# A change to a kernel

A Trainium2 kernel in raw Bass. Each change is traced through the code before it is run; then its result is given, and at the end why.

## The inputs

The reference program's inputs, by name, type and shape:

~~~text
L0_attn_x: float32 [2, 1024, 512]
L0_attn_Wq: float32 [512, 512]
L0_attn_bq: float32 [512]
L0_attn_Bq: float32 [16, 512]
L0_attn_Aq: float32 [512, 16]
L0_attn_Wk: float32 [512, 512]
L0_attn_bk: float32 [512]
L0_attn_Bk: float32 [16, 512]
L0_attn_Ak: float32 [512, 16]
L0_attn_Wv: float32 [512, 512]
L0_attn_bv: float32 [512]
L0_attn_Bv: float32 [16, 512]
L0_attn_Av: float32 [512, 16]
L0_attn_Wo: float32 [512, 512]
L0_attn_bo: float32 [512]
L0_attn_Bo: float32 [16, 512]
L0_attn_Ao: float32 [512, 16]
L0_ffn_Wg: float32 [512, 8]
L0_ffn_W1: float32 [8, 512, 704]
L0_ffn_W3: float32 [8, 512, 704]
L0_ffn_W2: float32 [8, 704, 512]
L0_ffn_sw1: float32 [512, 704]
L0_ffn_sw3: float32 [512, 704]
L0_ffn_sw2: float32 [704, 512]
~~~

## The kernel

This version passes the check below. Parts that the changes do not touch are left out, as marked.

~~~python
from contextlib import ExitStack
import concourse.bass as bass
from concourse import mybir
F32 = mybir.dt.float32
FR = mybir.dt.float32r
BF16 = mybir.dt.bfloat16
U32 = mybir.dt.uint32
ACT = mybir.ActivationFunctionType
ALU = mybir.AluOpType
AX = mybir.AxisListType
P = 128
B, L, D = 2, 1024, 512
T = B * L
NT = T // P
DC = D // P
HEADS = 16
HD = D // HEADS
HG = P // HD
NG = HEADS // HG
RANK = 16
LORA = 8.0 / RANK
SCALE = float(HD) ** -0.5
HALF = 512
KC = L // P
E = 8
CAP = T // E
F = 704
# ... lines 28 to 34 stand in the diff
    def __init__(self, nc, start, end):
        self.nc, self.at, self.end = nc, start, end
    def __call__(self, name, shape, dt):
        size = mybir.dt.size(dt)
        for n in shape[1:]:
            size *= n
        t = self.nc.alloc_sbuf_tensor_at(name, shape, dt, offset=self.at)
        self.at += (size + 31) // 32 * 32
        assert self.at <= self.end, (name, self.at, self.end)
        return t
class Chain:
    def __init__(self, eng, sem, base=0):
        self.eng, self.sem, self.base, self.k = eng, sem, base, 0
    def __call__(self, ins):
        ins.then_inc(self.sem, 1)
# ... lines 50 to 69 left out
LAST_EVEN = ("m vl mm mlm mm om e mm m pmi "
             "- pm mpmqm ipm v mp p pp mmm q "
             "vivv p - rpi pnhq p vv - pz qpp "
             "p v")
LAST_ODD = ("- - - - - vle - pi - - "
            "oq pp ipvi i - qp p - pp n "
            "vv - pq p - - php vvp z pq "
            "pp lvve")
HALVES = 4 * NG
ZERO_HALVES = (2, 6)
SUMS = [7] * (HALVES - 3) + [6, 7, 6]
def adds(n):
    return sum(2 * (k - 1) for k in SUMS[:n])
def lates(n):
    return sum(KC - k for k in SUMS[:n])
# ... lines 85 to 90 stand in the diff
PRO_PROJ = [(1, 0), (1, 1), (0, 0), (0, 1), (1, 0), (1, 1), (0, 0)]
def half_order(slot, last):
    if last and slot:
        text = (LAST_FIRST, LAST_EVEN, LAST_ODD)[slot - 1]
    else:
        text = ODD if slot % 2 else EVEN
    return [() if word == "-" else tuple(word) for word in text.split()]
def half_uses(slot, last):
    odd = slot % 2
    if last and slot:
        uses = smax_uses(1, EARLY[1]) + smax_uses(2, 0, LAST_EARLY) if slot == 1 else smax_uses(1, LAST_EARLY)
    else:
        uses = smax_uses(1, EARLY[odd]) + smax_uses(2, 0, EARLY[1 - odd])
    order = []
    for work in half_order(slot, last):
        for w in work:
            if w == "m":
                order.append(uses.pop(0))
            elif w == "r":
# ... lines 110 to 122 left out
        before = len(PRO_USES) if self.first else n_uses(h + 3, last and h > 0)
        self.before = before
# ... lines 125 to 154 left out
def emit(nc, ctx, x, W, bias, bo, Bm, Am, Wg, W1, W3, W2, sw1, sw3, sw2, out):
    sems = {}
    def sem(name):
        if name not in sems:
            sems[name] = ctx.enter_context(nc.semaphore(name))
        return sems[name]
    bank = [ctx.enter_context(nc.psum_tensor(f"bank{i}", [P, 512], F32))[:] for i in range(8)]
    work, score_bank = bank[0:WORK], bank[WORK:WORK + SCORE]
    pj, ov, dn = bank[5:8]
    wt_d = nc.dram_tensor("wt_d", [4, 2, P, DC, D], F32).ap()
    v_d = nc.dram_tensor("v_d", [T, D], F32).ap()
    attn_d = nc.dram_tensor("attn_d", [2, D, T], F32).ap()
    xd_d = nc.dram_tensor("xd_d", [E * CAP, D], F32).ap()
    gate_d = nc.dram_tensor("gate_d", [E * CAP, 1], F32).ap()
    oe_d = nc.dram_tensor("oe_d", [E * CAP, D], F32).ap()
# ... lines 170 to 175 left out
    ident = keep("ident", [P, P], F32)
    ones32 = keep("ones32", [P, HD], F32)
    zeros = keep("zeros", [P, D // 8], F32)
# ... lines 179 to 183 left out
    plane = [[att(f"plane_{m}{s}", [P, L], FR) for s in ("hi", "lo")] for m in "qk"]
    Wsl = att("Wsl", [P, 2, 2, DC, P], FR)
    V = [att(f"V{i}", [P, KC, P], F32) for i in range(2)]
    small_at = att.at
    bcol = att("bcol", [P, 2], F32)
# ... lines 189 to 195 left out
    Ks.append(att("Ks1", [P, HG, L], FR))
    prob = [att(f"prob{i}", [P, HG, HALF], F32) for i in range(RING)]
    sum_at = att.at - RING * HG * HALF * 4
    psum = att("psum", [P, HG, HALF], F32)
    stp = Arena(nc, overlay, att.at)
    w_raw = [stp(f"w_raw{i}", [P, DC, D], F32) for i in range(2)]
    xin = [stp(f"xin{i}", [P, D], F32) for i in range(4)]
    fresh = Arena(nc, small_at - V_BYTES * 2, small_at)
    xin += [fresh(f"xin{i}", [P, D], F32) for i in range(4, 8)]
    w_stage = [[stp(f"w_stage{i}{s}", [P, D], FR) for s in ("hi", "lo")] for i in range(2)]
    wv = [stp(f"wv{s}", [P, DC, D], FR) for s in ("hi", "lo")]
    bv_bc = stp("bv_bc", [P, D], F32)
    v_sb = [stp(f"v_sb{i}", [P, D], F32) for i in range(2)]
    bs = stp("bs", [P, 4, D], FR)
    as_ = stp("as_", [P, 4, D], FR)
# ... lines 211 to 217 stand in the diff
    freed = early.at
    at = [[early(f"at{i}{s}", [P, DC, P], FR) for s in ("hi", "lo")] for i in range(4)]
    wo = [early(f"wo{s}", [P, DC, D], FR) for s in ("hi", "lo")]
    xr = [early(f"xr{i}", [P, D], F32) for i in range(4)]
    early_end = early.at
    bo_bc = early("bo_bc", [P, D], F32)
    wg_raw = early("wg_raw", [P, DC, E], F32)
    st6 = early("st6", [P, NT, 6], F32)
    mv = early("mv", [P, NT, 2], F32)
    ln_v, ln_s, ln_r, ln_t, ln_scale, ln_shift = (early(f"ln_{n}", [P, NT], F32) for n in ("v", "s", "r", "t", "scale", "shift"))
    mid = Arena(nc, small_at - V_BYTES, overlay)
    raw2 = [mid(f"raw2_{i}", [P, D], F32) for i in range(2)]
    r3 = {n: mid(f"r3_{n}", [P, NT, E], F32) for n in ("lg", "d", "ex", "c", "oh", "s0", "s1", "io")}
    r2 = {n: mid(f"r2_{n}", [P, NT], F32) for n in ("mx", "sm", "gate", "em", "ps", "keep", "flat", "t")}
    tri = mid("tri", [P, P], BF16)
# ... lines 233 to 237 left out
    ln2_v, ln2_s, ln2_r, ln2_t, ln2_scale, ln2_shift = (mid(f"ln2_{n}", [P, NT], F32) for n in ("v", "s", "r", "t", "scale", "shift"))
    gate_sb = mid("gate_sb", [P, E * CAP // P], F32)
    wide = Arena(nc, overlay, sum_at)
    rows_b = wide("rows_b", [P, NT // 2, D], F32)
# ... lines 242 to 245 left out
    xdi = [late(f"xdi{i}", [P, D], F32) for i in range(2)]
    late_at = late.at
    w13 += [[late(f"w13_{c}{s}", [P, 2 if c < FC - 1 else 1, DC, P], FR) for s in ("hi", "lo")] for c in (4, 5)]
    gate = Arena(nc, late_at, late.at)
    wgp = [gate(f"wgp{s}", [P, DC, P], FR) for s in ("hi", "lo")]
    lgT = gate("lgT", [E, T], F32)
    ffn = Arena(nc, freed, early_end)
    w2 = [ffn(f"w2{s}", [P, FC, D], FR) for s in ("hi", "lo")]
    sa = [ffn(f"sa{i}", [P, 512], F32) for i in range(2)]
    hid = [[ffn(f"hid{i}{s}", [P, 512], FR) for s in ("hi", "lo")] for i in range(2)]
    oe_sb = [ffn(f"oe_sb{i}", [P, D], F32) for i in range(2)]
    last_hid = xdi[0][:].bitcast(FR)
    block = ctx.enter_context(nc.Block())
    def score_at(v, i):
        if v.n == HALVES - 1:
            return (score_bank + work)[i % (SCORE + WORK)]
        return score_bank[i % SCORE]
    def f32(ap):
# ... lines 264 to 269 stand in the diff
        k = (n - 1) * DC + dc
        return (k % 4, k // 4) if n < 3 else (k % 2, 2 + (k - 2 * DC) // 2)
    def x1_bank(t):
        return bank[(2, 3, 5)[t % 3]]
    def o_bank(t):
        return pj if t < NT // 2 else bank[(0, 1, 4)[t % 3]]
    def cols(i, j):
        return bass.ds(i * 512 + j * P, P)
    def slot_cols(k, j):
        return slice(k * CAP + j * P, k * CAP + (j + 1) * P)
    def up_cols(wd, c):
        return wd.rearrange("(c p) h -> p c h", p=P)[:, :, c * P:min((c + 1) * P, F)]
    @block.sync
    def _(sp):
# ... lines 284 to 290 stand in the diff
        def load_w(n):
# ... lines 292 to 299 stand in the diff
        def store_w(n):
            for dc in range(DC):
                i, _ = staged(n, dc)
# ... lines 303 to 326 stand in the diff
            dst, parts = ((Qs[b], (0, 1, 0)), (Ks[b], (0, 0, 1)))[m]
            for hh in (2 * pair, 2 * pair + 1):
                for r, s in enumerate(parts):
                    sp.dma_start(f32(dst[32 * r:32 * r + 32, hh, :]),
                                 f32(plane[m][s][32 * hh:32 * hh + 32, :])).then_inc(sem(f"{'qk'[m]}_stack_{pair}"), 16)
        def put_mrow(b, hf, need):
            sp.wait_ge(sem("wk_done"), need)
            for hh in range(HG):
                sp.dma_start(f32(Qs[b][96:97, hh, hf * HALF:(hf + 1) * HALF]),
                             f32(mrow[4 * hh:4 * hh + 4, :])).then_inc(sem("mrow_ld"), 16)
        def next_mrow(v):
            if ("mrow",) in v.uses:
                put_mrow((v.slot + 1) % 4 // 2, 1 - v.hf, value(v.number(v.find(("mrow",)) + 1)))
        def stack_unit(b, k_need, q_need, v=None):
            sp.wait_ge(sem("pj_done"), k_need)
            stack(b, 1, 0)
            sp.wait_ge(sem("pj_done"), q_need)
            stack(b, 0, 0)
            if v is not None:
# ... lines 346 to 355 stand in the diff
            sp.wait_ge(sem(f"v_st{i}"), 16 * NT // 4)
        sp.wait_ge(sem("x_t"), NT)
        load_v(0, 0)
        store_w(3)
        put_mrow(0, 0, PRO_USES.index(("mrow",)) + 1)
        def half(v):
            if v.proj and v.slot % 2 == 0:
                stack_unit(1 - v.b, value(v.projected()), value(v.projected(1)), v)
                c, used = value(v.g * P + (v.h // 4 * P + v.b * P)), value(v.halves(KC))
                if v.first:
                    for i in range(2):
                        sp.wait_ge(sem(f"v_st{i}"), 16 * NT // 2)
                else:
                    sp.wait_ge(sem("pv_done"), used)
                load_v(1 - v.b, c)
            elif v.proj and v.slot == 1:
                c, need = value((v.g + 1) * P), value(v.projected())
                sp.wait_ge(sem("pj_done"), need)
                load_slot(c)
# ... lines 375 to 394 left out
        def clear(i):
# ... lines 396 to 399 left out
            sp.dma_start(xd_d.rearrange("(p n) (a b) -> p (n a) b", p=P, a=8)[:, i * n * 8:(i + 1) * n * 8, :],
                         zeros[:].unsqueeze(1).to_broadcast([P, n * 8, D // 8])).then_inc(sem("xd_zero"), 16)
        def load_wo():
            for m in "qk":
                for pair in range(HG // 2):
                    sp.wait_ge(sem(f"{m}_stack_{pair}"), 2 * NG * 96)
            for i in range(2):
                sp.wait_ge(sem(f"w_st{i}"), 32 * 4)
            for s in range(2):
                sp.dma_start(f32(wo[s][:]), wt_d[3, s]).then_inc(sem("wo_ld"), 16)
# ... lines 410 to 412 left out
        def load_bo(v):
            sp.wait_ge(sem("pv_done"), v.halves(KC))
            sp.dma_start(bo_bc[:], bo.rearrange("(o d) -> o d", o=1).to_broadcast([P, D])).then_inc(sem("bo_ld"), 16)
# ... lines 416 to 428 left out
        def store(v):
# ... lines 430 to 432 left out
            for s, part in enumerate((f32(attn_hi[:]), attn_sb[hf][:])):
                sp.dma_start(attn_d[s][bass.ds(r, P), b * L + hf * HALF:b * L + (hf + 1) * HALF],
# ... lines 435 to 470 left out
        def load_slots(e):
            for j in range(2):
# ... lines 473 to 476 left out
                sp.dma_start(xdi[j][:], xd_d[bass.ds(r, P), :]).then_inc(sem(f"xd_ld{j}"), 16)
        def expert_weights(e):
            return [w[bass.ds(e, 1)].rearrange("o a b -> (o a) b") for w in (W1, W3, W2)]
# ... lines 480 to 497 left out
            if t < 14:
                sp.wait_ge(sem("out_rdy"), t + 1)
            else:
                sp.wait_ge(sem("out_rdy_v"), t - 13)
            sp.dma_start(out_rows[t * P:(t + 1) * P, :], rows(t)).then_inc(sem("out_st"), 16)
        sp.wait_ge(sem("out_st"), 16 * NT)
    @block.gpsimd
    def _(po):
        po.memset(ident[:], 0.0).then_inc(sem("blank"), 1)
        po.memset(ones32[:], 1.0).then_inc(sem("const"), 1)
        po.memset(zeros[:], 0.0).then_inc(sem("zeros"), 1)
        po.wait_ge(sem("blank"), 1)
        po.affine_select(out=ident[:], in_=ident[:], compare_op=ALU.not_equal, fill=1.0, base=0,
                         pattern=[[-1, P]], channel_multiplier=1).then_inc(sem("const"), 1)
# ... lines 512 to 522 stand in the diff
        t = V_FIRST
        for w in "".join(PRO_ORDER.split()):
            if w == "a":
                store_v(t)
                t += 1
        for i in range(2):
            po.wait_ge(sem(f"w_st{i}"), 32 * 4)
        po.memset(f32(Ks[1][96:97, :, :]), 1.0).then_inc(sem("ks_ones"), 1)
        po.wait_ge(sem("ks_ones"), 2)
        def sums(n):
            if n:
                po.wait_ge(sem("den_done"), n)
            for kc in range(1, SUMS[n]):
                for p in range(2):
                    pr = slice(2 * p, 2 * p + 2)
# ... lines 538 to 563 left out
        po.affine_select(out=tri[:], in_=tri[:], compare_op=ALU.is_ge, fill=0.0, base=0,
                         pattern=[[1, P]], channel_multiplier=-1).then_inc(sem("rt_const"), 1)
# ... lines 566 to 570 left out
        for t in range(NT):
            po.indirect_dma_start(out=xd_d, out_offset=bass.IndirectOffsetOnAxis(ap=sidx[:, t:t + 1], axis=0),
# ... lines 573 to 575 left out
        for t in range(NT):
            po.indirect_dma_start(out=gate_d, out_offset=bass.IndirectOffsetOnAxis(ap=sidx[:, t:t + 1], axis=0),
                                  in_=r2["gate"][:, t:t + 1], in_offset=None, bounds_check=E * CAP - 1,
                                  oob_is_err=False).then_inc(sem("gate_put"), 16)
        def store_oe(e):
            for i in range(2):
                po.wait_ge(sem("oe_rdy"), e * 2 + (i + 3))
                po.dma_start(oe_d[bass.ds(e * CAP + i * P, P), :], oe_sb[i][:]).then_inc(sem(f"oe_st{i}"), 16)
# ... lines 584 to 588 left out
        for t in range(NT):
            po.indirect_dma_start(out=rows(t), out_offset=None, in_=oe_d,
                                  in_offset=bass.IndirectOffsetOnAxis(ap=sidx[:, t:t + 1], axis=0),
                                  bounds_check=E * CAP - 1, oob_is_err=False,
                                  compute_op=ALU.add).then_inc(sem(f"all_added{t}"), 16)
    @block.tensor
    def _(pe):
        def split3(dst, lhs, rhs):
            for dc in range(DC):
                for k, (a, b) in enumerate(SPLIT):
                    mm = nc.tensor.matmul(dst, lhs(a, dc), rhs(b, dc), start=dc == 0 and k == 0,
                                          stop=dc == DC - 1 and k == 2)
            return mm
        def turn(dst, src):
            for c in range(DC):
                mm = nc.tensor.transpose(dst[:, c * P:(c + 1) * P], src[:, c * P:(c + 1) * P], ident[:])
# ... lines 605 to 615 stand in the diff
            pe.wait_ge(sem("b_lo"), n + 1)
            pe.wait_ge(sem(f"w_ld{n % 2}"), 16 * (n // 2 + 1))
            for dc in range(start, stop):
                k = n * DC + dc
                dst = w_bank(k)
                if k >= 2:
                    pe.wait_ge(sem("w_lo"), k - 1)
                for oc in range(DC):
                    nc.tensor.matmul(dst[:, oc * P:(oc + 1) * P], w_raw[n % 2][:, oc, dc * P:(dc + 1) * P],
                                     ident[:], start=oc == 0, stop=False, is_transpose=True)
                mm = nc.tensor.matmul(dst, bs[0:RSTACK, m, dc * P:(dc + 1) * P], as_[0:RSTACK, m, :],
                                      start=False, stop=True)
                mm.then_inc(sem("w_mm"), 1)
# ... lines 629 to 634 stand in the diff
        def make_v(t, quarters=range(DC)):
# ... lines 636 to 641 stand in the diff
                for k, (a, p) in enumerate(SPLIT):
                    mm = nc.tensor.matmul(bank[6 + t % 2], xT[a][:, dc, t * P:(t + 1) * P], wv[p][:, dc, :],
# ... lines 644 to 659 stand in the diff
                if n is not None:
                    pe.wait_ge(sem("pj_done"), n)
            cols = slice(b * L + ph * HALF, b * L + (ph + 1) * HALF)
            for dc in quarters:
                for k, (a, p) in enumerate(SPLIT):
                    mm = nc.tensor.matmul(pj, Wsl[:, m, a, dc, :], xT[p][:, dc, cols], start=dc == 0 and k == 0,
                                          stop=dc == DC - 1 and k == 2)
            if DC - 1 in quarters:
                mm.then_inc(sem("pj_full"), 1)
        def use(j, kind, slot, nm_need):
            dst = work[j % WORK]
            if kind[0] == "smax":
                _, ahead, hh, qt, part = kind
                b, hf = (slot + ahead) % 4 // 2, (slot + ahead) % 2
                q0 = hf * HALF + qt * P
                mm = nc.tensor.matmul(dst, Qs[b][0:96, hh, q0:q0 + P], Ks[b][0:96, hh, part * 512:part * 512 + 512],
                                      start=True, stop=True)
            else:
                pe.wait_ge(sem("nm_rdy"), nm_need)
                mm = nc.tensor.transpose(dst[0:16, 0:P], nm[:], ident[:])
            mm.then_inc(sem("wk_full"), 1)
        for n, (m, ph) in enumerate(PRO_PROJ[:4]):
# ... lines 682 to 684 left out
            turn_x(8 + 2 * n, 10 + 2 * n)
            if n:
                make_v(7 + n)
        pe.wait_ge(sem("x_lo"), NT)
        n, piece, part, dc = 0, 0, 0, 0
        for w in "".join(PRO_ORDER.split()):
# ... lines 691 to 699 left out
            elif w == "v":
                make_v(V_FIRST + part // DC, (part % DC,))
                part += 1
            elif w == "p":
# ... lines 704 to 706 left out
            elif w == "w":
                weights(3, dc, dc + 1)
                dc += 1
        pe.wait_ge(sem("ks_ones"), 1)
        pe.wait_ge(sem("w_lo"), 4 * DC)
        pe.wait_ge(sem("v_done"), NT)
        def score(v, i):
# ... lines 714 to 717 left out
            elif i >= SCORE:
                pe.wait_ge(sem("wk_done"), v.number(0))
            elif not v.first:
# ... lines 721 to 725 left out
        def values(v, kc):
# ... lines 727 to 732 left out
            for hh in range(HG):
                mm = nc.tensor.matmul(ov[hh * HD:(hh + 1) * HD, :], V[b][:, kc % KC, hh * HD:(hh + 1) * HD],
# ... lines 735 to 757 left out
        def project(t, quarters=range(DC)):
            if 0 in quarters:
# ... lines 760 to 763 left out
                elif t < NT // 2:
                    pe.wait_ge(sem("y_done"), t)
                elif t >= NT // 2 + 3:
# ... lines 767 to 775 left out
        def half(v):
            pe.wait_ge(sem("mrow_ld"), v.halves(64, 64))
            if v.n == 2:
                pe.wait_ge(sem("ks_ones"), 2)
            j, piece, kc = 0, 0, -1
            for i in range(HG * KC):
                score(v, i)
                for w in v.order[i]:
# ... lines 784 to 787 left out
                    elif w == "l" and not v.first:
                        late_sum(*late.pop(0))
                    elif w == "e" and not v.first:
                        early_sum(early.pop(0))
                    elif w == "p" and v.proj:
# ... lines 793 to 796 left out
                    elif w == "p" and v.last and v.slot >= 2:
                        project(4 * (v.slot - 2) + piece // DC, (piece % DC,))
                        piece += 1
                    elif w in "mr":
# ... lines 801 to 820 left out
        def logits(i):
# ... lines 822 to 824 left out
            elif i == 0:
                pe.wait_ge(sem("at_done"), 4 * NG + 1)
            split3(bank[6 + i % 2], lambda a, dc: wgp[a][:, dc, :],
                   lambda p, dc: xT[p][:, dc, i * 512:(i + 1) * 512]).then_inc(sem("lg_full"), 1)
        def up_half(c, half, width, rhs):
            return split3(bank[2 * (c % 2) + half][:, 0:width], lambda a, dc: w13[c][a][:, half, dc, :], rhs)
# ... lines 831 to 837 left out
        def down_tiles(c, tiles, last=False):
            products = SPLIT if c < FC - 1 else ((0, 0), (0, 1))
            for i in tiles:
                for k, (a, p) in enumerate(products):
                    lhs = last_hid if last else hid[c % 2][a][:]
                    mm = nc.tensor.matmul(bank[4 + i], lhs[:, i * P:(i + 1) * P], w2[p][:, c, :],
# ... lines 844 to 874 left out
        for t in range(NT):
            mm = nc.tensor.transpose(bank[6][:, t * E:(t + 1) * E], lgT[:, t * P:(t + 1) * P], ident[0:E, 0:E])
# ... lines 877 to 881 left out
        nc.tensor.matmul(bank[7][:, 0:P], tri[:], choices, start=True, stop=True)
        nc.tensor.matmul(bank[7][:, P:2 * P], allone[:], choices, start=True, stop=True).then_inc(sem("rt_mm"), 1)
# ... lines 884 to 898 left out
        turn_slots(0, bank[0:2])
# ... lines 900 to 906 left out
        def expert(e, k, first=False, last=False):
            q, sets = e * FC + 2 * FC, e * FC + FC
            for c in range(1, FC):
# ... lines 910 to 914 left out
                if c == 3 and not last:
                    pe.wait_ge(sem("xd_lo"), e * 2 + 2)
                    turn_slots(e + 1, bank[6:8])
# ... lines 918 to 943 left out
                down(c - 1, q3, again, 512)
        down(FC - 3, q3, again, 512)
        pe.wait_ge(sem("conv2"), again + FC)
        pe.wait_ge(sem("hid_lo"), q3 + (FC + 1))
        down_tiles(FC - 2, (0, 1))
        pe.wait_ge(sem("hid_lo"), q3 + (FC + 2))
        for i in (0, 1):
            down_tiles(FC - 1, (i,), last=True).then_inc(sem("last_full"), 1)
        for i in (2, 3):
            down_tiles(FC - 2, (i,))
            down_tiles(FC - 1, (i,), last=True).then_inc(sem("last_full"), 1)
    @block.scalar
    def _(ac):
        ACTV = nc.scalar.activation
        ac.sem_inc(sem("oe_rdy"), 2)
# ... lines 959 to 969 stand in the diff
            for dc in range(start, stop):
                i, before = staged(n, dc)
                ac.wait_ge(sem("w_mm"), n * DC + dc + 1)
                if n and before:
                    ac.wait_ge(sem(f"w_st{i}"), 32 * before)
                ACTV(w_stage[i][0][:] if n else wv[0][:, dc, :], w_bank(n * DC + dc),
                     ACT.Identity).then_inc(sem("w_hi"), 1)
        def turned_x(start, stop):
            for t in range(start, stop):
# ... lines 979 to 994 stand in the diff
            if stack_need is not None:
                for pair in range(HG // 2):
                    ac.wait_ge(sem(f"{'qk'[m]}_stack_{pair}"), stack_need)
            ACTV(plane[m][0][:, ph * HALF:(ph + 1) * HALF], pj, ACT.Identity,
                 bias=bcol[:, m:m + 1]).then_inc(sem("pl_hi"), 1)
        for n, (m, ph) in enumerate(PRO_PROJ[:4]):
            plane_hi(m, ph, n + 1, 48, None)
            turned_x(8 + 2 * n, 10 + 2 * n)
        i, dc = 4, 0
        for w in "".join(PRO_ORDER.split()):
            if w == "q":
                plane_hi(*PRO_PROJ[i], i + 1, 48, 96)
                i += 1
            elif w == "s":
                weights(3, dc, dc + 1)
                dc += 1
        for i in range(2):
            ac.wait_ge(sem(f"w_st{i}"), 32 * 4)
            ac.wait_ge(sem(f"v_st{i}"), 16 * NT // 2)
        def half(v):
            done = 0
            for kc in range(KC):
# ... lines 1017 to 1023 left out
                for hh in range(HG):
                    i = HG * kc + hh
                    ac.wait_ge(sem("st_full"), v.halves(HG * KC, i + 1))
                    ACTV(prob[kc % RING][:, hh, :], score_at(v, i), ACT.Exp, scale=SCALE).then_inc(sem("exp_done"), 1)
                    for w in v.order[i]:
                        if w == "o" and not v.first:
                            take_ov(v)
                        elif w == "h" and not v.first:
                            split_hi(v)
                        elif w == "q" and v.proj:
# ... lines 1034 to 1037 left out
        def take_ov(v):
# ... lines 1039 to 1041 left out
            ACTV(attn_sb[hf][:], ov, ACT.Copy).then_inc(sem("ov_read"), 1)
        def split_hi(v):
# ... lines 1044 to 1046 left out
            ACTV(attn_hi[:], dn, ACT.Identity).then_inc(sem("attn_hi"), 1)
        def root(k, start, stop):
            ac.wait_ge(sem("ln_var"), k)
            ACTV(ln_s[:, start:stop], ln_v[:, start:stop], ACT.Sqrt).then_inc(sem("ln_root"), 1)
        def x1(k, start, stop):
            ac.wait_ge(sem("ln_shift"), k)
            for t in range(start, stop):
                ACTV(rows(t), rows(t), ACT.Identity, scale=ln_scale[:, t:t + 1],
                     bias=ln_shift[:, t:t + 1]).then_inc(sem("x1_rdy"), 1)
# ... lines 1056 to 1062 left out
        def wgp_split():
            ac.wait_ge(sem("wgp_zero"), 2)
            ac.wait_ge(sem("wg_ld"), 16)
            ACTV(wgp[0][:, :, 0:E], wg_raw[:], ACT.Identity).then_inc(sem("wgp_hi"), 1)
# ... lines 1067 to 1069 left out
        def take_logits(i):
            ac.wait_ge(sem("lg_full"), i + 1)
            ACTV(lgT[:, i * 512:(i + 1) * 512], bank[6 + i % 2][0:E, :], ACT.Copy).then_inc(sem("lg_ev"), 1)
        def conv(kind, c, sets, need):
            if kind == 13:
# ... lines 1075 to 1077 left out
                ACTV(w13[c][0][:], raw13[c % 2][:, 0:1 + (c < FC - 1)], ACT.Identity).then_inc(sem("conv13_hi"), 1)
            else:
# ... lines 1080 to 1082 left out
                ACTV(w2[0][:, c], raw2[c % 2][:], ACT.Identity).then_inc(sem("conv2_hi"), 1)
        def step(c, q, width, last=False):
# ... lines 1085 to 1087 left out
            ACTV(sa[r][p0:P, 0:width], bank[2 * r][0:P - p0, 0:width], ACT.Silu).then_inc(sem("sa_rdy"), 1)
# ... lines 1089 to 1091 left out
            ACTV((last_hid if last else hid[r][0][:])[p0:P, 0:width], sa[r][p0:P, 0:width], ACT.Identity).then_inc(sem("hid_hi"), 1)
# ... lines 1093 to 1103 left out
        def slots_hi(e, k, banks):
            for j in range(2):
                ac.wait_ge(sem("xd_t"), e * 2 + (j + 1))
                ACTV(xT[0][:, :, slot_cols(k, j)], banks[j].rearrange("p (c n) -> p c n", c=DC),
# ... lines 1108 to 1128 left out
        ACTV(r3["ex"][:], r3["d"][:], ACT.Exp).then_inc(sem("rt_ex"), 1)
# ... lines 1130 to 1135 left out
        def take_oe(after):
            ac.wait_ge(sem("used2"), after * FC + (2 * FC + 2))
            for i in range(2):
                if not (isinstance(after, int) and after == 1):
                    ac.wait_ge(sem(f"oe_st{i}"), after * 16 - 16)
                ACTV(oe_sb[i][:], bank[4 + i], ACT.Copy,
                     scale=gate_sb[:, bass.ds(after * 2 - 2 + i, 1)]).then_inc(sem("oe_rdy"), 1)
        def expert(e, k, first=False, last=False):
            steps(e * FC + 2 * FC, CAP, (e + 1, e * FC + FC), (e + 2, e * FC + 2 * FC), between=None if first else e,
                  slots=None if last else (e + 1, 1 - k, bank[6:8]))
        steps(FC, 512, None, (1, FC), turned_after=FC - 1, slots=(0, 0, bank[0:2]))
# ... lines 1147 to 1155 left out
        def normalised(start, stop):
            for t in range(start, stop):
                ACTV(rows(t), rows(t), ACT.Identity, scale=ln2_scale[:, t:t + 1],
                     bias=ln2_shift[:, t:t + 1]).then_inc(sem("out_rdy"), 1)
        def root2(k, start, stop):
            ac.wait_ge(sem("ln_var"), k)
            ACTV(ln2_s[:, start:stop], ln2_v[:, start:stop], ACT.Sqrt).then_inc(sem("ln_root"), 1)
# ... lines 1163 to 1166 left out
                ac.wait_ge(sem("ln_shift"), 4)
                normalised(0, 4)
        normalised(4, 12)
        root2(5, 12, NT)
        ac.wait_ge(sem("ln_shift"), 5)
        normalised(12, 14)
    @block.vector
    def _(ve):
        TT, TS, RED = nc.vector.tensor_tensor, nc.vector.tensor_scalar, nc.vector.tensor_reduce
        ve.sem_inc(sem("at_done"), 1)
        ve.sem_inc(sem("h_done"), 2)
        ve.sem_inc(sem("hid_lo"), 2)
        for i in range(2):
            ve.sem_inc(sem(f"at_st{i}"), 32)
        def turned(i, j, src, hi, lo):
# ... lines 1182 to 1192 stand in the diff
        def weights(n, start=0, stop=DC):
            for dc in range(start, stop):
                i, before = staged(n, dc)
                hi, lo = (w_stage[i][s][:] if n else wv[s][:, dc, :] for s in range(2))
                ve.wait_ge(sem("w_hi"), n * DC + dc + 1)
                if n and before:
                    ve.wait_ge(sem(f"w_st{i}"), 32 * before)
                TT(lo, w_bank(n * DC + dc), f32(hi), ALU.subtract).then_inc(sem("w_lo"), 1)
        def turned_x(start, stop):
            for t in range(start, stop):
                turned(t // 4, t % 4, bank[t % 4], "x_hi", "x_lo")
        def make_v(t):
            ve.wait_ge(sem("v_mm"), t + 1)
# ... lines 1206 to 1225 stand in the diff
            nc.vector.scalar_tensor_tensor(out=plane[m][1][:, part], in0=pj, scalar=bcol[:, m:m + 1],
                                           in1=f32(plane[m][0][:, part]), op0=ALU.add,
                                           op1=ALU.subtract).then_inc(sem("pj_done"), 1)
        def use(kind, j, n, hf, stack_need):
            src = work[j % WORK]
            ve.wait_ge(sem("wk_full"), n)
            if kind[0] == "smax":
                _, ahead, hh, qt, part = kind
                ins = RED(mx[(hf + ahead) % 2][:, 4 * hh + qt, part:part + 1], src, AX.X, ALU.max)
            else:
                if stack_need is not None:
                    ve.wait_ge(sem("mrow_ld"), stack_need)
                ins = nc.vector.tensor_copy(mrow[:], src[0:16, 0:P])
            ins.then_inc(sem("wk_done"), 1)
            if kind == LAST_SMAX:
                ve.wait_ge(sem("wk_done"), n)
                RED(nm[:], mx[1 - hf][:], AX.X, ALU.max, negate=True).then_inc(sem("nm_rdy"), 1)
        for n, (m, ph) in enumerate(PRO_PROJ[:4]):
            plane_lo(m, ph, n + 1)
            turned_x(8 + 2 * n, 10 + 2 * n)
            if n:
                make_v(7 + n)
        n, i, t, dc = 0, 4, V_FIRST, 0
        for w in "".join(PRO_ORDER.split()):
# ... lines 1250 to 1252 left out
            elif w == "a":
                make_v(t)
                t += 1
            elif w == "q":
                plane_lo(*PRO_PROJ[i], i + 1)
                i += 1
            elif w == "s":
                weights(3, dc, dc + 1)
                dc += 1
        def half(v):
            j, done, quarter = 0, 0, 0
            for i in range(HG * KC):
                for w in v.order[i]:
# ... lines 1266 to 1268 left out
                    elif w == "q" and v.proj:
# ... lines 1270 to 1272 left out
                    elif w == "i" and not v.first:
                        invert(v, quarter, quarter + 1)
                        quarter += 1
                    elif w == "n" and not v.first:
                        norm_out(v)
                    elif w == "z" and not v.first:
                        split_lo(v)
                    elif w == "q" and v.last and v.slot >= 2:
# ... lines 1281 to 1288 left out
        def norm_out(v):
# ... lines 1290 to 1292 left out
            TT(dn, attn_sb[hf][:], dn, ALU.mult).then_inc(sem("norm_done"), 1)
        def split_lo(v):
            ve.wait_ge(sem("attn_hi"), v.n)
            TT(attn_sb[1 - v.hf][:].bitcast(FR), dn, f32(attn_hi[:]), ALU.subtract).then_inc(sem("at_done"), 1)
# ... lines 1297 to 1314 left out
        def scales(k, start, stop):
            r, tt, v, scale = (x[:, start:stop] for x in (ln_r, ln_t, ln_v, ln_scale))
            ve.wait_ge(sem("ln_root"), k)
            link(nc.vector.reciprocal(r, ln_s[:, start:stop]))
            link(TT(tt, r, r, ALU.mult))
            link(TT(tt, tt, v, ALU.mult))
            link(TS(tt, tt, -0.5, 1.5, ALU.mult, ALU.add))
            link(TT(scale, r, tt, ALU.mult))
            nc.vector.scalar_tensor_tensor(out=ln_shift[:, start:stop], in0=mv[:, start:stop, 0], scalar=-1.0, in1=scale,
                                           op0=ALU.mult, op1=ALU.mult).then_inc(sem("ln_shift"), 1)
# ... lines 1325 to 1334 left out
        def conv(kind, c, sets):
            if kind == 13:
                ve.wait_ge(sem("conv13_hi"), sets * FC + (c + 1))
                TT(w13[c][1][:], raw13[c % 2][:, 0:1 + (c < FC - 1)], f32(w13[c][0][:]), ALU.subtract).then_inc(sem("conv13"), 1)
            else:
                ve.wait_ge(sem("conv2_hi"), sets * FC + (c + 1))
                p0 = tail(c)
                TT(w2[1][p0:P, c], raw2[c % 2][p0:P, :], f32(w2[0][p0:P, c]), ALU.subtract).then_inc(sem("conv2"), 1)
        def step(c, q, width, last=False):
            r, p0 = c % 2, tail(c)
            gated = bank[2 * r + 1] if c < FC - 1 else bank[2 * r]
            ve.wait_ge(sem("sa_rdy"), q + (c + 1))
            TT(sa[r][p0:P, 0:width], gated[p0:P, 0:width], sa[r][p0:P, 0:width], ALU.mult).then_inc(sem("h_done"), 1)
# ... lines 1348 to 1350 left out
            TT(rest, sa[r][p0:P, 0:width], f32(high[p0:P, 0:width]),
               ALU.subtract).then_inc(sem("hid_lo"), 1)
# ... lines 1353 to 1357 left out
        TT(wgp[1][:, :, 0:E], wg_raw[:], f32(wgp[0][:, :, 0:E]), ALU.subtract).then_inc(sem("wgp_lo"), 1)
# ... lines 1359 to 1374 left out
        def over_e(t):
            return t[:].unsqueeze(2).to_broadcast([P, NT, E])
# ... lines 1377 to 1380 left out
        nc.vector.tensor_copy(r3["lg"][:], by_t(bank[6])).then_inc(sem("lg_read"), 1)
        ve.wait_ge(sem("lg_read"), 1)
        link(RED(r2["mx"][:], r3["lg"][:], AX.X, ALU.max))
        TT(r3["d"][:], r3["lg"][:], over_e(r2["mx"]), ALU.subtract).then_inc(sem("rt_d"), 1)
        ve.wait_ge(sem("rt_d"), 1)
        ve.wait_ge(sem("iota"), 1)
        link(nc.vector.scalar_tensor_tensor(out=r3["c"][:], in0=r3["d"][:], scalar=0.0, in1=r3["io"][:],
                                            op0=ALU.is_equal, op1=ALU.mult))
# ... lines 1389 to 1396 left out
        link(nc.vector.tensor_copy(r3["s0"][:, 1:NT, :], by_t(bank[7], 1)[:, 0:NT - 1, :]))
# ... lines 1398 to 1402 left out
        TT(r3["c"][:], by_t(bank[7]), r3[a][:], ALU.add).then_inc(sem("pos_rdy"), 1)
        ve.wait_ge(sem("pos_rdy"), 1)
        link(TT(r3["c"][:], r3["c"][:], r3["oh"][:], ALU.mult))
        link(RED(r2["ps"][:], r3["c"][:], AX.X, ALU.add))
        link(TS(r2["keep"][:], r2["ps"][:], float(CAP), None, ALU.is_le))
        link(nc.vector.scalar_tensor_tensor(out=r2["flat"][:], in0=r2["em"][:], scalar=float(CAP), in1=r2["ps"][:],
                                            op0=ALU.mult, op1=ALU.add))
        link(TS(r2["t"][:], r2["keep"][:], -2.0 * E * CAP, 3.0 * E * CAP - 1.0, ALU.mult, ALU.add))
        link(TT(r2["t"][:], r2["t"][:], r2["flat"][:], ALU.add))
        nc.vector.tensor_copy(sidx[:], r2["t"][:]).then_inc(sem("routed"), 1)
        def slots_lo(e, k, banks):
            for j in range(2):
                ve.wait_ge(sem("xd_hi"), e * 2 + (j + 1))
                part = slot_cols(k, j)
                TT(xT[1][:, :, part], banks[j].rearrange("p (c n) -> p c n", c=DC), f32(xT[0][:, :, part]),
                   ALU.subtract).then_inc(sem("xd_lo"), 1)
# ... lines 1419 to 1427 left out
        def add_shared(i, q):
            ve.wait_ge(sem("used2"), q + (FC + 2))
            ve.wait_ge(sem(f"scat{i}"), 16 * 4)
            for j in range(4):
# ... lines 1432 to 1434 left out
                TT(rows(t), bank[4 + j], rows(t), ALU.add).then_inc(sem("acc_done"), 1)
# ... lines 1436 to 1441 left out
        steps(FC, 512, None, 1, slots=(0, 0, bank[0:2]), turned_after=FC - 1)
        add_shared(1, FC)
        def expert(e, k, last=False):
            steps(e * FC + 2 * FC, CAP, e + 1, e + 2, slots=None if last else (e + 1, 1 - k, bank[6:8]))
# ... lines 1446 to 1464 left out
        def scales2(k, start, stop):
            r, tt, v, scale = (x[:, start:stop] for x in (ln2_r, ln2_t, ln2_v, ln2_scale))
            ve.wait_ge(sem("ln_root"), k)
            link(nc.vector.reciprocal(r, ln2_s[:, start:stop]))
            link(TT(tt, r, r, ALU.mult))
            link(TT(tt, tt, v, ALU.mult))
            link(TS(tt, tt, -0.5, 1.5, ALU.mult, ALU.add))
            link(TT(scale, r, tt, ALU.mult))
            nc.vector.scalar_tensor_tensor(out=ln2_shift[:, start:stop], in0=mv2[:, start:stop, 0], scalar=-1.0, in1=scale,
                                           op0=ALU.mult, op1=ALU.mult).then_inc(sem("ln_shift"), 1)
# ... lines 1475 to 1482 left out
        for t in range(12, NT):
# ... lines 1484 to 1486 left out
            TT(rows(t), bank[t - 8], rows(t), ALU.add).then_inc(sem("acc_done"), 1)
# ... lines 1488 to 1491 left out
        for t in (14, 15):
            TS(rows(t), rows(t), ln2_scale[:, t:t + 1], ln2_shift[:, t:t + 1], ALU.mult,
# ... lines 1494 to 1496 left out
_OUTS = [((B, L, D), "float32")]
def build(nc, args):
# ... lines 1499 to 1501 left out
    with ExitStack() as ctx:
        emit(nc, ctx, by_name["L0_attn_x"], per["W"], per["b"][:3], per["b"][3], per["B"], per["A"], *ff, by_name["out"])
# ... lines 1504 to 1520 left out
~~~

## The check

Each version is built for the chip and then run in the instruction-level simulator with its race detector on. The run must end, and the outputs must be finite and agree with the reference within bounds. A version can fail by a data race, a semaphore race, a deadlock, NaN or inf, wrong values, a read of memory that it has not written, or a refusal by the build. The simulator fills memory that was never written with NaN and refuses most reads of bytes that still belong to an earlier tile. The race detector takes semaphore waits and drains, with what follows from them, as order. Queue order serves between TensorE's matmuls and transposes, except in the row-tile case below; on another engine it does not order a compute instruction's write after an earlier compute instruction's read, whatever the distance. It also counts as data races, when nothing orders them, two engines on one PSUM bank and 32-partition quadrant, reads included; two matmuls from different row tiles of one tiling mode into one bank and quadrant; and two Pool instructions in which different Q7 cores both read or both write the same 16 partitions, the cores being counted from each operand's start partition. A wait on an engine's compute instruction covers its earlier compute instructions. Most reads of SBUF or PSUM bytes last written under another tensor's name are refused, padding included.

## Change 1, to the kernel above

~~~diff
--- before.py
+++ after.py
@@ -28,7 +28,7 @@
 FC = 6
 FTAIL = F - 5 * P
 EPS = 1e-5
-W_ORDER = (2, 0, 1, 3)
+W_ORDER = (2, 1, 0, 3)
 RSTACK = 80
 SPLIT = ((0, 0), (0, 1), (1, 0))
 class Arena:
@@ -85,6 +85,7 @@
 LAST_SMAX = smax_uses(1)[-1]
 PRO_USES = smax_uses(1) + smax_uses(2, 0, 4) + [("mrow",)] + smax_uses(2, 4, EARLY[0])
 V_FIRST = 11
+FIRST_ORDER = "AAAAB xx WWWW B V x WW V x WW B V x WW V x WW V x B V x V V".replace(" ", "")
 PROJECTED = 7 + 4 * (2 * NG - 2)
 PRO_ORDER = ("vvvv a vm vm vm vm a wm pm pmm pm pm s vm vmm q vm vm a wm vm s vmm vm "
              "vm a pm pmm pm pm wm mm s q vm vm vmm vm a wm m s r pmm pmm pmm pmm q")
@@ -211,7 +212,8 @@
     spare = Arena(nc, small_at - V_BYTES * 2 - 2 * DC * DC * P * 2 - 4 * L * 4, small_at)
     w_stage += [[spare(f"w_stage{i}{s}", [P, D], FR) for s in ("hi", "lo")] for i in (2, 3)]
     raw = Arena(nc, region, small_at)
-    lora_a = raw("lora_a", [P, DC, 4, 2 * RANK], F32)
+    lora_c = raw("lora_c", [P, 4, DC, RANK], F32)
+    lora_a = raw("lora_a", [P, 4, DC, 3, 2 * RANK], F32)
     lora_b = raw("lora_b", [P, 4, D], F32)
     early = Arena(nc, region, small_at - V_BYTES)
     rows_a = early("rows_a", [P, NT // 2, D], F32)
@@ -264,6 +266,8 @@
         return ap.bitcast(F32)
     def rows(t):
         return (rows_a if t < NT // 2 else rows_b)[:, t % (NT // 2)]
+    def a_bank(n):
+        return bank[(7, 6, 3, 2)[n]]
     def w_bank(k):
         return bank[(4 if k < 3 * DC else WORK) + k % 2]
     def staged(n, dc):
@@ -284,7 +288,7 @@
         def value(e):
             return e if isinstance(e, int) else sp.snap(e)
         for m in range(4):
-            sp.dma_start(lora_a[:, :, m, 0:RANK], Am[m].rearrange("(c p) r -> p c r", p=P)).then_inc(sem("lora_ld"), 16)
+            sp.dma_start(lora_c[:, m], Am[m].rearrange("(p c) r -> p c r", c=DC)).then_inc(sem("lora_ld"), 16)
         def load_b(m):
             for r in range(0, RSTACK, RANK):
                 sp.dma_start(lora_b[r:r + RANK, m], Bm[m]).then_inc(sem("b_ld_first" if m == W_ORDER[0] else "b_ld"), 16)
@@ -292,8 +296,8 @@
             if n >= 2:
                 sp.wait_ge(sem("w_mm"), DC * (n - 1))
             sp.dma_start(w_raw[n % 2][:], W[W_ORDER[n]].rearrange("(c p) d -> p c d", p=P)).then_inc(sem(f"w_ld{n % 2}"), 16)
-        def load_x(i):
-            for t in range(4 * i, 4 * i + 4):
+        def load_x(start, stop):
+            for t in range(start, stop):
                 if t >= 8:
                     sp.wait_ge(sem("x_t"), t - 7)
                 sp.dma_start(xin[t % 8][:], x_rows[t * P:(t + 1) * P, :]).then_inc(sem(f"x_ld{t % 8}"), 16)
@@ -303,24 +307,27 @@
                 sp.wait_ge(sem("w_lo"), n * DC + dc + 1)
                 for s in range(2):
                     sp.dma_start(wt_d[W_ORDER[n], s][:, dc, :], f32(w_stage[i][s][:])).then_inc(sem(f"w_st{i}"), 16)
+        load_b(W_ORDER[0])
+        load_x(0, 1)
         load_w(0)
-        load_b(W_ORDER[0])
-        load_x(0)
+        load_x(1, 2)
         load_w(1)
         for m in W_ORDER[1:]:
             load_b(m)
-        load_x(1)
+        load_x(2, 4)
+        sp.dma_start(bv_bc[:], bias[2].rearrange("(o d) -> o d", o=1).to_broadcast([P, D])).then_inc(sem("bv_ld"), 16)
+        load_x(4, 6)
         load_w(2)
-        sp.dma_start(bv_bc[:], bias[2].rearrange("(o d) -> o d", o=1).to_broadcast([P, D])).then_inc(sem("bv_ld"), 16)
-        load_x(2)
+        load_x(6, 8)
         store_w(1)
-        store_w(2)
+        def load_part(m, c):
+            for s in range(2):
+                sp.dma_start(f32(Wsl[:, m, s]), wt_d[m, s][:, :, bass.ds(c, P)]).then_inc(sem("qk"[m] + "_ld"), 16)
+            sp.dma_start(bcol[:, m:m + 1],
+                         bias[m][bass.ds(c, P)].rearrange("(p o) -> p o", o=1)).then_inc(sem("qk"[m] + "_ld"), 16)
         def load_slot(c):
             for m in (1, 0):
-                for s in range(2):
-                    sp.dma_start(f32(Wsl[:, m, s]), wt_d[m, s][:, :, bass.ds(c, P)]).then_inc(sem("qk"[m] + "_ld"), 16)
-                sp.dma_start(bcol[:, m:m + 1],
-                             bias[m][bass.ds(c, P)].rearrange("(p o) -> p o", o=1)).then_inc(sem("qk"[m] + "_ld"), 16)
+                load_part(m, c)
         def load_v(b, c):
             sp.dma_start(V[b][:], v_rows[:, b * KC:(b + 1) * KC, bass.ds(c, P)]).then_inc(sem(f"v_ld{b}"), 16)
         def stack(b, m, pair):
@@ -346,10 +353,16 @@
                 next_mrow(v)
             stack(b, 1, 1)
             stack(b, 0, 1)
+        load_x(8, 10)
+        for i in range(4):
+            sp.wait_ge(sem(f"w_st{i}"), 32)
+        load_part(1, 0)
+        store_w(2)
+        load_x(10, 12)
         for i in range(4):
             sp.wait_ge(sem(f"w_st{i}"), 32 * 2)
-        load_slot(0)
-        load_x(3)
+        load_part(0, 0)
+        load_x(12, 16)
         load_w(3)
         stack_unit(0, 2, 4)
         for i in range(2):
@@ -512,11 +525,8 @@
         def store_v(t):
             po.wait_ge(sem("v_done"), t + 1)
             po.dma_start(v_d[t * P:(t + 1) * P, :], v_sb[t % 2][:]).then_inc(sem(f"v_st{t % 2}"), 16)
-        po.wait_ge(sem("const"), 2)
-        po.memset(lora_a[:, :, :, RANK:2 * RANK], 0.0).then_inc(sem("as_zero"), 1)
+        po.memset(lora_a[:], 0.0).then_inc(sem("as_zero"), 1)
         po.wait_ge(sem("as_zero"), 1)
-        po.memset(f32(as_[0:RSTACK]), 0.0).then_inc(sem("as_zero"), 1)
-        po.wait_ge(sem("as_zero"), 2)
         po.memset(f32(Ks[0][96:97, :, :]), 1.0).then_inc(sem("ks_ones"), 1)
         for t in range(V_FIRST):
             store_v(t)
@@ -605,11 +615,12 @@
             return mm
         pe.sem_inc(sem("used2"), 2)
         pe.wait_ge(sem("const"), 2)
-        pe.wait_ge(sem("lora_ld"), 16 * 4)
-        pe.wait_ge(sem("as_zero"), 1)
-        for oc in range(DC):
-            mm = nc.tensor.transpose(bank[7][:, oc * P:(oc + 1) * P], lora_a[:, oc].rearrange("p m r -> p (m r)"), ident[:])
-        mm.then_inc(sem("a_t"), 1)
+        pe.wait_ge(sem("a_wide"), 1)
+        for n in range(4):
+            for c in range(DC):
+                mm = nc.tensor.transpose(a_bank(n)[0:RSTACK, c * P:(c + 1) * P],
+                                         lora_a[:, W_ORDER[n], c].rearrange("p g r -> p (g r)")[:, 0:RSTACK], ident[:])
+            mm.then_inc(sem("a_t"), 1)
         def weights(n, start=0, stop=DC):
             m = W_ORDER[n]
             pe.wait_ge(sem("a_lo"), n + 1)
@@ -629,6 +640,8 @@
         def turn_x(start, stop):
             for t in range(start, stop):
                 pe.wait_ge(sem(f"x_ld{t % 8}"), t // 8 * 16 + 16)
+                if t in (2, 3):
+                    pe.wait_ge(sem("a_lo"), 4)
                 if t >= 4:
                     pe.wait_ge(sem("x_lo"), t - 3)
                 turn(bank[t % 4], xin[t % 8]).then_inc(sem("x_t"), 1)
@@ -636,6 +649,8 @@
             if 0 in quarters:
                 pe.wait_ge(sem("w_lo"), DC)
                 pe.wait_ge(sem("x_lo"), t + 1)
+                if t == 0:
+                    pe.wait_ge(sem("a_lo"), 2)
                 if t >= 2:
                     pe.wait_ge(sem("v_done"), t - 1)
             for dc in quarters:
@@ -644,16 +659,17 @@
                                           start=dc == 0 and k == 0, stop=dc == DC - 1 and k == 2)
             if DC - 1 in quarters:
                 mm.then_inc(sem("v_mm"), 1)
-        weights(0)
-        turn_x(0, 4)
-        weights(1)
-        pe.wait_ge(sem("a_lo"), 4)
-        for t in range(2):
-            make_v(t)
-        turn_x(4, 8)
-        weights(2)
-        for t in range(2, 8):
-            make_v(t)
+        x, k, t = 0, 0, 0
+        for w in FIRST_ORDER:
+            if w == "x":
+                turn_x(x, x + 1)
+                x += 1
+            elif w == "W":
+                weights(k // DC, k % DC, k % DC + 1)
+                k += 1
+            elif w == "V":
+                make_v(t)
+                t += 1
         def project_unit(m, ph, b, quarters, n, ld_need):
             if 0 in quarters:
                 pe.wait_ge(sem("qk"[m] + "_ld"), ld_need)
@@ -959,11 +975,12 @@
         def turned(i, j, src, full, done):
             ac.wait_ge(sem(full[0]), i * 4 + (j + 1 + full[1]))
             ACTV(xT[0][:, :, cols(i, j)], src.rearrange("p (c n) -> p c n", c=DC), ACT.Identity).then_inc(sem(done), 1)
-        def factors(n):
+        def a_factor(n):
+            ac.wait_ge(sem("a_t"), n + 1)
+            ACTV(as_[0:RSTACK, W_ORDER[n]].rearrange("p (n c) -> p n c", c=DC),
+                 a_bank(n)[0:RSTACK, :].rearrange("p (c n) -> p n c", c=DC), ACT.Copy, scale=LORA).then_inc(sem("a_ev"), 1)
+        def b_factor(n):
             m = W_ORDER[n]
-            ac.wait_ge(sem("a_t"), 1)
-            for r in (0, 32):
-                ACTV(as_[r:r + RANK, m], bank[7][32 * m:32 * m + RANK, :], ACT.Copy, scale=LORA).then_inc(sem("a_ev"), 1)
             ac.wait_ge(sem("b_ld" if n else "b_ld_first"), 16 * (RSTACK // RANK) * (3 if n else 1))
             ACTV(bs[0:RSTACK, m], lora_b[0:RSTACK, m], ACT.Identity).then_inc(sem("b_hi"), 1)
         def weights(n, start=0, stop=DC):
@@ -979,16 +996,20 @@
                 turned(t // 4, t % 4, bank[t % 4], ("x_t", 0), "x_hi")
         ac.wait_ge(sem("zeros"), 1)
         ACTV(nm[:, 0:1], zeros[:, 0:1], ACT.Copy)
-        ac.wait_ge(sem("as_zero"), 2)
-        factors(0)
-        weights(0)
-        factors(1)
-        turned_x(0, 4)
-        weights(1)
-        factors(2)
-        factors(3)
-        turned_x(4, 8)
-        weights(2)
+        x, k, na, nb = 0, 0, 0, 0
+        for w in FIRST_ORDER:
+            if w == "A":
+                a_factor(na)
+                na += 1
+            elif w == "B":
+                b_factor(nb)
+                nb += 1
+            elif w == "x":
+                turned_x(x, x + 1)
+                x += 1
+            elif w == "W":
+                weights(k // DC, k % DC, k % DC + 1)
+                k += 1
         def plane_hi(m, ph, n, slot_need, stack_need):
             ac.wait_ge(sem("pj_full"), n)
             ac.wait_ge(sem("qk"[m] + "_ld"), slot_need)
@@ -1182,11 +1203,20 @@
             ve.wait_ge(sem(hi), i * 4 + (j + 1))
             TT(xT[1][:, :, cols(i, j)], src.rearrange("p (c n) -> p c n", c=DC), f32(xT[0][:, :, cols(i, j)]),
                ALU.subtract).then_inc(sem(lo), 1)
-        def factors(n):
+        ve.wait_ge(sem("as_zero"), 1)
+        ve.wait_ge(sem("lora_ld"), 16 * 4)
+        nc.vector.tensor_copy(lora_a[:, :, :, :, 0:RANK].rearrange("p m c g r -> p (m c) g r"),
+                              lora_c[:].rearrange("p m c r -> p (m c) r").unsqueeze(2).to_broadcast([P, 4 * DC, 3, RANK])
+                              ).then_inc(sem("a_wide"), 1)
+        def a_factor(n):
             m = W_ORDER[n]
-            ve.wait_ge(sem("a_ev"), 2 * n + 2)
-            nc.vector.scalar_tensor_tensor(out=as_[64:64 + RANK, m], in0=bank[7][32 * m:32 * m + RANK, :], scalar=LORA,
-                                           in1=f32(as_[0:RANK, m]), op0=ALU.mult, op1=ALU.subtract).then_inc(sem("a_lo"), 1)
+            ve.wait_ge(sem("a_ev"), n + 1)
+            low = as_[64:64 + RANK, m].rearrange("p (n c) -> p n c", c=DC)
+            nc.vector.scalar_tensor_tensor(out=low, in0=a_bank(n)[64:64 + RANK, :].rearrange("p (c n) -> p n c", c=DC),
+                                           scalar=LORA, in1=f32(low), op0=ALU.mult,
+                                           op1=ALU.subtract).then_inc(sem("a_lo"), 1)
+        def b_factor(n):
+            m = W_ORDER[n]
             ve.wait_ge(sem("b_hi"), n + 1)
             TT(bs[32:32 + RANK, m], lora_b[32:32 + RANK, m], f32(bs[32:32 + RANK, m]),
                ALU.subtract).then_inc(sem("b_lo"), 1)
@@ -1206,20 +1236,25 @@
             if t >= 2:
                 ve.wait_ge(sem(f"v_st{t % 2}"), 16 * (t // 2))
             TT(v_sb[t % 2][:], bank[6 + t % 2], bv_bc[:], ALU.add).then_inc(sem("v_done"), 1)
-        factors(0)
-        weights(0)
-        factors(1)
-        turned_x(0, 4)
-        weights(1)
-        factors(2)
-        factors(3)
-        ve.wait_ge(sem("bv_ld"), 16)
-        for t in range(2):
-            make_v(t)
-        turned_x(4, 8)
-        weights(2)
-        for t in range(2, 8):
-            make_v(t)
+        x, k, t, na, nb = 0, 0, 0, 0, 0
+        for w in FIRST_ORDER:
+            if w == "A":
+                a_factor(na)
+                na += 1
+            elif w == "B":
+                b_factor(nb)
+                nb += 1
+            elif w == "x":
+                turned_x(x, x + 1)
+                x += 1
+            elif w == "W":
+                weights(k // DC, k % DC, k % DC + 1)
+                k += 1
+            elif w == "V":
+                if t == 0:
+                    ve.wait_ge(sem("bv_ld"), 16)
+                make_v(t)
+                t += 1
         def plane_lo(m, ph, n):
             part = slice(ph * HALF, (ph + 1) * HALF)
             ve.wait_ge(sem("pl_hi"), n)
~~~

### Trace

1. Hunks in order.
- `W_ORDER` becomes (2, 1, 0, 3).
- `FIRST_ORDER` drives the prologues of PE, ACT and DVE.
- New `lora_c` [P,4,4,16]; `lora_a` grows to [P,4,4,3,32]; `lora_b` moves up.
- `a_bank(n)` gives banks 7, 6, 3, 2.
- The A load goes to `lora_c` with `(p c)` rows.
- `load_x(start, stop)`.
- Sync loads are reordered; `load_part` is new.
- Split `w_st` waits, `load_part(1, 0)`, `store_w(2)`, `load_part(0, 0)`.
- Pool: one `lora_a` memset; the `const` wait and the `as_` memset go.
- PE: 16 transposes, `a_wide`, `a_t`; `a_lo` waits in `turn_x` and `make_v`; the string loop.
- ACT: `a_factor`, `b_factor`, loop; the `as_zero` 2 wait goes.
- DVE: broadcast copy, `a_factor`, `b_factor`, loop.

2. String count. A = 4. B = 1+1+1+1 = 4. W = 4+2+2+2+2 = 12. x = 2+6 = 8. V = 8 (six single, then "V V"). These equal the old totals: weights 0 to 2, x 0 to 7, V 0 to 7. Later semaphore constants keep their values.

3. Are the A values right? `lora_c[p, m, c, r]` = A[4p+c, r]. The copy puts it at columns 0, 32 and 64 of each 96-wide row, and the memset leaves 16:32 and 48:64 zero. The transpose takes columns 0:80, so bank[j, c·128+p] holds A[4p+c] in rows 0:16, 32:48, 64:80. ACT writes `as_` as "p (n c)" from "p (c n)": column 4n+c gets bank column c·128+n, which is A[4n+c]. Column order is natural. ACT now writes all rows 0:80, so the removed `as_` memset is replaced under the same name. DVE computes LORA·bank − hi in rows 64:80 in place, all operands starting at partition 64. The stack is hi, hi, lo as before.

4. Order on `lora_a`. Pool memset increments `as_zero`; DVE waits `as_zero` 1 and `lora_ld` 64; PE waits `a_wide` 1. The wait on 64 is the full count of four DMAs. The copy has four dims with the partition, SBUF to SBUF. The transposes are fp32 into an fp32 bank with 80 output partitions.

5. Does removing `po.wait_ge(sem("const"), 2)` matter? The memset of `lora_a` now follows `affine_select` on `ident` with no wait. Both start at partition 0 with 128 partitions, so the same core owns the same 16 partitions in both, and the tensors differ. The next Pool instruction, the `Ks[0][96:97]` memset, starts at partition 96 and so uses a different core count. It stands behind `po.wait_ge(sem("as_zero"), 1)`, which covers all earlier Pool instructions.

6. Banks 7, 6, 3, 2. ACT reads `a_bank(n)` after `a_t` n+1 while PE writes other banks. DVE reads after `a_ev` n+1, when ACT has moved to the next bank. Reuse: `make_v(0)` writes bank 6 (n=1) after `a_lo` 2; `make_v(1)` writes bank 7 (n=0), also covered. `turn_x` t=2 writes bank 2 (n=3) and t=3 bank 3 (n=2), both behind `a_lo` 4. t=0 and t=1 use banks 0 and 1, which are fresh. `w_bank` is 4 or 5 for k<12.

7. Does `lora_b` or `lora_a` collide with a later writer? The `raw` arena now holds 1024 + 6144 + 8192 = 15360 bytes from `region`, against 2048 + 8192 = 10240 before. The attention tensors share `region`, but their layout (lines 179 to 183) is left out. `xT` is a candidate only if it lies above `region`. Line 179 to 183 or the `keep` list decides this, and it is not printed. What is visible: ACT `turned_x(0)` now runs after one B only, with `lora_b[m]` for n=1..3 still unread. The old code also ran `turned_x(0, 4)` before `factors(2)` and `factors(3)`, so `xT` cannot overlap the old range; only the added 5120 bytes are open.

8. The last B is now late: after x6, before V5. `spare` starts at small_at − 2·2·V_BYTES-style offsets: V_BYTES·2 = 8192, Wsl part 8192 (two halves of 2·4·4·128·2 = 8192), planes 16384. So `w_stage[2]`, `w_stage[3]` take the first 8192 bytes of `plane`. `xin[4..7]` take V. Step 8's "offsets" resolve to exactly plane, Wsl, V before `small_at`. `Wsl` is therefore disjoint from `w_stage`, and `load_part(1, 0)` ahead of `store_w(2)` overwrites no staging buffer.

9. Staging. `staged(1, dc)` gives slots 0..3 with before 0; n=2 gives slots 0..3 with before 1, waiting `w_st{i}` 32. n=1 is m=1 (K). Sync waits all `w_st{i}` 32 after `store_w(1)` and before `store_w(2)` is issued, so 32 is exact, and `load_part(1, 0)` reads `wt_d[1]`. Then 64 precedes `load_part(0, 0)` reading `wt_d[0]`, written by n=2. The swap in `W_ORDER` matches. `k_ld` and `q_ld` each reach 48. ACT's wait on `w_st{i}` 32 comes before the `w_lo` that releases the second pair of stores.

10. Deadlock check, sync against PE. Sync: `load_w(2)` waits `w_mm` 4, met by "WWWW", which needs `w_ld0`, `b_ld_first` and `a_lo` 1, all issued earlier. `load_x(6, 8)` follows. `store_w(1)` waits `w_lo` 5..8; PE before k=7 needs x2 and x3, `bv_ld` for V0, and `b_ld` 48·5 = 240 from three loads issued earlier. `load_x(8, 10)` waits `x_t` 1 and 2. k=8 on ACT waits `w_st0` 32, whose store needs only `w_lo` 5. k=8 on PE needs `b_lo` 3: the third B precedes it, after k=7. `store_w(2)` needs `w_lo` 12, which needs x4 and x5 only, already loaded. `load_x(10, 12)` waits `x_t` 3, 4; `load_x(12, 16)` waits 5..8, with x7 loaded. V7 needs `x_lo` 8, and x7 precedes it. V_t always follows x_t: V0 after x1, V1 after x2, V5 after x6, V6 after x7. `v_st` stores come from Pool after `v_done`. No cycle appears.

11. Semaphore exactness. `x_ld{t%8}`: the second load waits `x_t` t−7, which follows PE's wait on 16. `w_ld0`: the second load waits `w_mm` 4. `load_w(3)` waits `w_mm` 8. `bv_ld` is waited before V0.

12. Does `plane_hi` overwrite `w_stage[2]`, `[3]` too early? The first is K, waiting `k_ld` 48, formerly issued after all `w_st` 64. Now `load_part(1, 0)` is issued after `w_st` 32 only. `plane` order is q hi, q lo, k hi, k lo, so the 8192 bytes of staging sit in the q planes. The K writes at offset 8192 onward miss them. The Q writes wait `q_ld` 48, issued after `w_st{i}` 64. `plane_lo` follows `pl_hi`. This closes on `sp.wait_ge(sem(f"w_st{i}"), 32 * 2)`.

13. Weighing. No printed line yields a race, cycle or wrong index. The open items are the 5120 extra bytes of `raw` against unprinted layout and the legality of the strided 4-dim operands. The riskiest new access is the early K projection beside the `store_w(2)` DMAs, closed by the plane layout and the 64 wait before `load_part(0, 0)`. The forecast is a pass.

Verdict before the run: it passes the check (chance of passing: 66 in 100).

### Result

The version passed the check. It also gave the right result on a Trainium2 chip.

## Why change 1 passed

A near version failed with a data race:

~~~text
RaceCondition: Serialization hazard (Pool instruction with Q7 core 6 writing SBUF partitions 96-111 then Pool instruction with Q7 core 0 writing SBUF partitions 96-111): the earlier instruction is Pool instruction #10 and engine Pool is only synchronized with Pool instructions through #5 when the current instruction issues; two Q7 cores both reading, or both writing, the same 16 SBUF partitions at the same time can corrupt data and hang the Pool engine (seen on trn2 hardware). Make the Pool engine wait for the earlier instruction's completion before it issues the current one.
Earlier instruction:
[cut]
~~~

From that version to this one:

~~~diff
--- before.py
+++ after.py
@@ -527,4 +527,5 @@
             po.dma_start(v_d[t * P:(t + 1) * P, :], v_sb[t % 2][:]).then_inc(sem(f"v_st{t % 2}"), 16)
         po.memset(lora_a[:], 0.0).then_inc(sem("as_zero"), 1)
+        po.wait_ge(sem("as_zero"), 1)
         po.memset(f32(Ks[0][96:97, :, :]), 1.0).then_inc(sem("ks_ones"), 1)
         for t in range(V_FIRST):
~~~

The weak place is the Pool prologue. The change removes the `as_` memset, the wait `po.wait_ge(sem("as_zero"), 2)` and the wait on `const` 2. The memset of `Ks[0][96:97, :, :]` then directly follows full-width Pool writes.

The rule comes from the check: cores are counted from each operand's start partition, and two Pool instructions whose different cores write the same 16 partitions race when nothing orders them, whatever the tensors. `po.memset(lora_a[:], 0.0)` starts at partition 0, so core 6 writes partitions 96-111 (6·16 = 96). The `Ks[0]` memset starts at 96, so core 0 writes them.

`po.wait_ge(sem("as_zero"), 1)` orders the two, and a wait on an engine's compute instruction covers its earlier compute instructions. In the kernel before the change, the wait on `as_zero` 1 already ordered the `lora_a` memset before this one; the wait on `as_zero` 2 followed the `as_` memset, which covers partitions 0 to 79 only.

The near version lacks only that wait, and its message names core 6, then core 0, on partitions 96-111. The earlier instruction, #10, is cut from the message; it is likely the `lora_a` memset. The message reports corruption and hangs on trn2.

The Trainium skill, "GPSIMD Engine Reference", agrees that consecutive Pool instructions are no barrier between cores. The near version on a chip: not run.

The trace in hindsight. Step 5 decided it, naming the wait and the different core count.

Step 8 is false in "small_at − 2·2·V_BYTES-style offsets". The code subtracts V_BYTES·2 + 8192 + 16384 = 32768 (V_BYTES unprinted, taken as 4096). These are the three parts that the step then lists. With 4096-byte planes they span the planes, `Wsl` and V exactly, so the conclusion stands.

Steps 7, 8 and 12 rested on left-out lines: the arena layout and `V_BYTES`. Step 7 also leaned on the old code's order, and its "`xT` cannot overlap the old range" is too strong: before `turned_x(0, 4)` the old ACT code had already waited for the transposes of `lora_a` and read `lora_b` for two of the four matrices, so that order clears only the parts still unread.

The pass settles step 13's doubts: the 5120 added bytes of `raw` caused no reported conflict, and the strided operands built and ran correctly on the chip.

To carry over. When a change removes Pool instructions or their waits, check each pair of Pool writes that become neighbours. If they cover the same 16 partitions from different start partitions, a Pool wait that covers the earlier one, or an explicit drain, must stand between them, even for different tensors.
